# A change to a kernel

A Trainium2 kernel in raw Bass. Each change is traced through the code before it is run; then its result is given, and at the end why.

## The inputs

The reference program's inputs, by name, type and shape:

~~~text
L0_attn_x: float32 [4, 512, 256]
L0_attn_wq_codes: float32 [256, 2048]
L0_attn_wq_scales: float32 [8, 2048]
L0_attn_bq: float32 [2048]
L0_attn_wk_codes: float32 [256, 2048]
L0_attn_wk_scales: float32 [8, 2048]
L0_attn_bk: float32 [2048]
L0_attn_wv_codes: float32 [256, 2048]
L0_attn_wv_scales: float32 [8, 2048]
L0_attn_bv: float32 [2048]
L0_attn_wo_codes: float32 [2048, 256]
L0_attn_wo_scales: float32 [64, 256]
L0_attn_bo: float32 [256]
L0_ffn_W: float32 [256, 256]
L0_ffn_gate_w: float32 [8, 256]
L0_ffn_A: float32 [8, 16, 256]
L0_ffn_B: float32 [8, 256, 16]
L0_c: float32 [4, 256]
L0_wmod: float32 [256, 1536]
~~~

## The kernel

This version passes the check below. Parts that the changes do not touch are left out, as marked.

~~~python
import concourse.bass as bass
from concourse import mybir
from contextlib import ExitStack
def kernel_body(
    nc: bass.Bass,
    x: bass.AP,
    wq_codes: bass.AP,
    wq_scales: bass.AP,
    bq: bass.AP,
    wk_codes: bass.AP,
    wk_scales: bass.AP,
    bk: bass.AP,
# ... lines 13 to 25 left out
):
# ... lines 27 to 31 left out
    B, S, D = x.shape
    FEAT = wq_codes.shape[1]
    HD = 128
    P = 128
    PAIRS = FEAT // (2 * HD)
    PW = 2 * HD
    DC = D // P
    QT = S // P
# ... lines 40 to 42 left out
    SPP = SPB * B
# ... lines 44 to 50 left out
    NT = B * QT
    SCORE_SCALE = float(HD) ** -0.5
    assert D == 256 and S == 512 and ER == P and B == 4
    with ExitStack() as ctx:
# ... lines 55 to 63 left out
        x_nat, x_parts = sb_shared("x_nat", [P, NT, D], [P, 8, S])
        hT_hi = sb("hT_hi", [P, DC, B * S], f32r)
        hT_lo = sb("hT_lo", [P, DC, B * S], f32r)
        z, z_parts = sb_shared("z", [P, 2, QT, D], [P, 4, S])
        y_acc = sb("y_acc", [P, NT, D])
# ... lines 69 to 80 left out
        router_space, router_parts = sb_shared("router_space", [P, 2, 2, PW], [P, 2, S])
# ... lines 82 to 85 left out
        G = P // 32
        pB = sb("pB", [P, 2, G, QT, QT, 32])
        pT32, pT_lo = sb_shared("pT32", [P, 2, G, QT, QT, 32], [P, 2, G, QT, QT, 32])
# ... lines 89 to 91 left out
        o_hi, o_lo = sb("o_hi", [P, S], f32r), sb("o_lo", [P, S], f32r)
# ... lines 93 to 109 left out
        gb_row, gb_parts = sb_shared("gb_row", [P, B, D], [P, 2, S])
# ... lines 111 to 144 left out
        h32 = [u[:, 0:2], u[:, 2:4], chunks(y_acc[:, (B - 1) * QT:B * QT]),
               router_space[:, :, :, :].rearrange("p h t f -> p h (t f)")]
        def halves_of(v):
            return v.rearrange("p t d -> p (t d)").rearrange("p (i s) -> p i s", s=S)
# ... lines 149 to 155 stand in the diff
        def t_lo(pb, i):
            _, v, at = T_AT[pb][i]
            return v[:, at]
        def t_hi(pb, i):
            _, v, at = T_AT[pb][i]
# ... lines 161 to 173 left out
        def bank(name):
            return ctx.enter_context(nc.psum_tensor(name, [P, S], f32))
# ... lines 176 to 186 stand in the diff
        ld_c, c_tr, ld_vec, vec_tr, vec_ok, ld_wmod, ld_wmod2, ld_ffn = (
# ... lines 188 to 214 left out
        q_mm, q_hi_ok, q_ok = sem("q_mm"), sem("q_hi_ok"), sem("q_ok")
        k_mm, k_hi_ok, k_ok = sem("k_mm"), sem("k_hi_ok"), sem("k_ok")
        v_mm, v_hi_ok, v_lo_ok = sem("v_mm"), sem("v_hi_ok"), sem("v_lo_ok")
        s_mm, max_ok, exp_ok, inv_ok = (sem(n) for n in ("s_mm", "max_ok", "exp_ok", "inv_ok"))
        pB_ok, p_hi_ok, p_lo_ok = sem("pB_ok"), sem("p_hi_ok"), sem("p_lo_ok")
        p_land = [sem("p_land_even"), sem("p_land_odd")]
        o_mm, o_hi_ok, o_ok = sem("o_mm"), sem("o_hi_ok"), sem("o_ok")
        y_zero, y_mm, y_ok = sem("y_zero"), sem("y_mm"), sem("y_ok")
# ... lines 223 to 227 left out
        product_mm = {m: sem(f"{m}_product_mm") for m in "qk"}
        kept_ok = {m: sem(f"{m}_kept_ok") for m in "qk"}
        mix_sum, mix_hi, mix_ok = sem("mix_sum"), sem("mix_hi"), sem("mix_ok")
        t_subbed, t_high, t_ok = sem("t_subbed"), sem("t_high"), sem("t_ok")
# ... lines 232 to 240 left out
        def batch_of(s):
            return (s % SPP) // SPB
# ... lines 243 to 260 left out
        def ag_view(b, u):
            return (qv_ps if b else y_ps[0], ky_ps)[u][:, 0:2 * (ER + EXP)].rearrange("p (t n) -> p t n", t=2)
        def v_view(bank):
            return bank[:, :].rearrange("p (t f) -> p t f", t=2)
        def hwT_bank(b):
            return qv_ps
        MOVED = 16 * G * G
# ... lines 268 to 276 stand in the diff
                queue.dma_start(codes[m][:, :, :], rows[:, bass.ds(2 * p, 2), :]).then_inc(ld_w[m], 16)
# ... lines 278 to 302 left out
        def first_scales(m):
            return {"q": o_ps[0], "k": o_ps[1], "v": score_ps[1]}[m][:, :].rearrange("p (c n) -> p c n", c=2)
        mod_banks = (ky_ps, qv_ps)
        half_banks = dict(q=(qv_ps, o_ps[0]), k=(ky_ps, o_ps[1]))
# ... lines 307 to 313 stand in the diff
            sp.dma_start(c_raw[:, :], cond.rearrange("b (c p) -> (b c) p", p=P)).then_inc(ld_c, 16)
            first = x[0].rearrange("(p t) d -> p t d", p=P)
            sp.dma_start(x_nat[:, 0:2], first[:, 0:2]).then_inc(ld_x_first, 16)
            sp.dma_start(x_nat[:, 2:QT], first[:, 2:QT]).then_inc(ld_x[0], 16)
# ... lines 318 to 330 left out
            def pair(p, first=False, last=False):
                for s in range(SPP - 1 if last else SPP):
                    n = SPP * p + s
                    par = s % 2
                    sp.wait_ge(pB_ok, QT * (n + 1))
                    for a in range(G):
                        for g in range(G):
                            sp.dma_start(flat(pT32[32 * g:32 * (g + 1), par, a]),
                                         flat(pB[32 * a:32 * (a + 1), par, g])).then_inc(p_land[par], 16)
                    if last and s == 1:
                        sp.wait_ge(product_mm["k"], products(5, cycle(p, 0) + 1))
                        for b in range(B):
                            load_x(b)
# ... lines 344 to 353 left out
        def _(pool):
# ... lines 355 to 427 left out
            def parts_22(m, p):
                cut = (slice(None), 1, slice(HD, PW))
                both_parts(m, parts_of(m, p) + 3, w32[m][cut], w_hi[m][cut], w_lo[m][cut], one[:, 0:1].to_broadcast([P, HD]))
            def parts_s1(m, p):
                cut = (slice(None), 0, slice(HD, PW))
                both_parts(m, parts_of(m, p) + 4, s_sum(m, 1), w_hi[m][cut], w_lo[m][cut], one[:, 0:1].to_broadcast([P, HD]))
            def parts_s4(m, p):
                i = "qk".index(m)
                both_parts(m, parts_of(m, p) + 5, s_sum(m, 4), s_hi[:, i, 2], s_lo[:, i, 2], one[:, 0:1].to_broadcast([P, HD]))
            def mixed_low(m, src, count):
# ... lines 438 to 445 stand in the diff
                    pool.wait_ge(p_hi_ok, QT * n + kt + 1)
                    pool.tensor_tensor(turned(par, kt, pT_lo), turned(par, kt), split(pT_hi, kt).bitcast(f32),
                                       ALU.subtract).then_inc(p_lo_ok, 1)
# ... lines 449 to 455 left out
            def gate(b):
                pool.wait_ge(y_ok, QT * (SPP * (PAIRS - 1) + SPB * (b + 1)))
# ... lines 458 to 475 left out
            def first_pair():
                for s in range(SPP):
# ... lines 478 to 486 left out
                    elif s == 3:
                        product("v", 1)
                    elif s == 4:
                        product("q", 1)
                        product("k", 1)
                        input_lo(3)
# ... lines 493 to 504 stand in the diff
                    else:
# ... lines 506 to 523 stand in the diff
                                   ALU.subtract).then_inc(w_ok["v"], 1)
            def pair(p, last=False):
                for s in range(SPP):
# ... lines 527 to 551 left out
                    elif s == 3:
                        product("v", p + 1)
# ... lines 554 to 559 stand in the diff
                        parts_1("q", p + 1)
                        parts_1("k", p + 1)
                    elif s == 5:
                        pool.wait_ge(product_mm["k"], products(7, cycle(p, 1) + 1))
                        parts_s23("q", p + 1)
                    elif s == 6:
                        parts_s23("k", p + 1)
                    else:
                        v_weights_low(p)
                        parts_22("q", p + 1)
                        parts_22("k", p + 1)
                        parts_s1("q", p + 1)
                        parts_s1("k", p + 1)
                    if s % 4 in (1, 2):
                        for m in "qk":
                            mixed_low(m, u3 if s % 4 == 1 else u2, mixed)
                    if last and s == 5:
# ... lines 577 to 584 stand in the diff
            def weighted_rows(b):
# ... lines 586 to 595 left out
            pool.tensor_tensor(x_nat[:, rows], y_acc[:, rows], x_nat[:, rows], ALU.add).then_inc(x1_ok, 1)
# ... lines 597 to 601 left out
        def _(act):
# ... lines 603 to 631 left out
            act.activation(hT_hi[:, 1, tokens(0)], h32[0][:, 1], ACT.Copy).then_inc(h0_hi, 1)
            act.wait_ge(vec_tr, 1)
            act.activation(vecT[:, NH:VECS], score_ps[0][:, NH:VECS], ACT.Copy).then_inc(vec_ok, 1)
            act.activation(vecT[:, 0:NH], score_ps[0][:, 0:NH], ACT.Copy, scale=SCORE_SCALE).then_inc(vec_ok, 1)
            act.wait_ge(vec_ok, 2)
            act.activation(bias_now[:, 0:2], bias[:, 0:2, 0:2], ACT.Copy).then_inc(bias_ok, 1)
            act.wait_ge(bias_ok, 1)
            def q_high(count, j, bank=qv_ps):
                act.wait_ge(q_mm, count)
                act.activation(q_hi[:, :], bank[:, :], ACT.Identity, bias=bias_now[:, 0, j:j + 1]).then_inc(q_hi_ok, 1)
            def k_high(count, j, bank=ky_ps):
                act.wait_ge(k_mm, count)
                act.activation(k_hi[:, :], bank[:, :], ACT.Identity, bias=bias_now[:, 1, j:j + 1]).then_inc(k_hi_ok, 1)
            def v_out(count, par, half, bank=v_ps):
                act.wait_ge(v_mm, count)
# ... lines 647 to 655 stand in the diff
                act.wait_ge(product_mm[m], products(1, count))
                act.activation(mix_ps[m][:, :], first_ps[m][:, :], ACT.Copy).then_inc(kept_ok[m], 1)
            def sum_kept(m, i, to, count):
                act.wait_ge(product_mm[m], products(i, count))
                act.activation(to[m], mix_ps[m][:, :], ACT.Copy).then_inc(kept_ok[m], 1)
# ... lines 661 to 668 stand in the diff
            def normalise(b, tiles):
# ... lines 670 to 672 left out
                for t in tiles:
                    act.activation(z[:, b % 2, t], x_nat[:, b * QT + t], ACT.Identity, bias=shift[:, b, t:t + 1],
                                   scale=rstd[:, b, t:t + 1]).then_inc(zin_ok, 1)
            def input_cast(b, c):
                act.wait_ge(h_ev, DC * b + c + 1)
                act.activation(hT_hi[:, c, tokens(b)], h32[b][:, c], ACT.Copy).then_inc(hb_hi, 1)
# ... lines 679 to 708 left out
            def next_bias(p):
                act.wait_ge(k_hi_ok, 4 * p + SPP)
                act.activation(bias_now[:, :], bias[:, 0:2, bass.ds(2 * p + 2, 2)], ACT.Copy).then_inc(bias_ok, 1)
# ... lines 712 to 720 left out
            def v_weights_high(p):
                act.wait_ge(w_prod["v"], p + 2)
                act.activation(w_hi["v"][:, :, :], w32["v"][:, :, :], ACT.Copy).then_inc(w_hi_ok["v"], 1)
# ... lines 724 to 747 stand in the diff
                    if s == 6:
                        act.wait_ge(gate_tr, 1)
                        for i in range(2):
                            act.activation(gate_rows_out[i], o_ps[0][0:B, i * D:(i + 1) * D], ACT.Copy).then_inc(gate_ev, 1)
# ... lines 752 to 756 left out
                    if start:
                        exps(0, 0, range(QT - 1))
                        normalise(1, range(3, QT))
                        v_out(1, 0, 0, ky_ps)
                        exps(0, 0, range(QT - 1, QT))
# ... lines 762 to 769 stand in the diff
                    if s == 3:
                        normalise(3, range(1))
                    if not early:
                        o_high(n - 1)
# ... lines 774 to 789 left out
                    if start:
# ... lines 791 to 793 left out
                        act.activation(hT_hi[:, 1, tokens(1)], h32[1][:, 1], ACT.Copy).then_inc(h1_hi, 1)
                    if s == 1:
                        act.wait_ge(mod2_mm, 1)
# ... lines 797 to 806 stand in the diff
                        next_bias(0)
                    if s < 4:
                        next_weights(0, s)
            def pair(p, last=False):
                for s in range(SPP):
# ... lines 812 to 827 left out
                    if t == 0:
                        exps(n, s, range(3))
                        for m in "qk":
                            sum_kept(m, 6, u2, now)
                        exps(n, s, range(3, QT))
                        o_high(n - 1)
                        for m in "qk":
# ... lines 835 to 841 stand in the diff
                    else:
                        exps(n, s, range(QT))
                        for m in "qk":
                            mixed_high(m, u3 if t == 1 else u2, 2 * now - 2 + t)
                        o_high(n - 1)
                        if last and s == 1:
                            act.wait_ge(ld_ga, 16)
                            act.wait_ge(bo_mm, 1)
                            act.activation(bo_row, first_ps["q"][:, 0:D], ACT.Copy).then_inc(bo_ok, 1)
                        if last and s == 2:
                            act.wait_ge(ffn_tr, 1)
# ... lines 853 to 859 stand in the diff
                        act.wait_ge(ffn_tr, 3)
# ... lines 861 to 866 stand in the diff
                        next_weights(p, s)
                    if last and s == 0:
                        for m in "qk":
                            act.wait_ge(w_ok[m], parts_of(m, PAIRS))
                        act.wait_ge(gate_kept, 16 * 2)
                        act.dma_start(ga_row[:, :], bass.AP(gate_dram.tensor, 0, [[0, P], [2 * D, B], [1, D]])).then_inc(ld_ga, 16)
                        act.wait_ge(w_ok["v"], PAIRS)
                        act.dma_start(w_raw, ffn_w.rearrange("(c p) d -> p c d", p=P)).then_inc(ld_ffn, 16)
                    if last and s == 1:
                        for c in range(O // P):
                            act.dma_start(b_raw[:, c], lora_b[:, c * P:(c + 1) * P, :].rearrange("e p r -> p e r")).then_inc(ld_b, 16)
# ... lines 878 to 884 stand in the diff
            def odds(g):
# ... lines 886 to 888 left out
            def weighted_lora_out(b):
                act.wait_ge(hw_tr, b + 1)
                act.activation(hwT[b], hwT_bank(b)[:, :], ACT.Copy).then_inc(hwT_ok, 1)
            def ffn_input_high(b):
                for c in range(DC):
                    ffn_input_out(b, c, (qv_ps, ky_ps)[c])
            for kt in range(QT):
                act.wait_ge(end_tr, kt + 1)
                act.activation(end_hi[:, 1, kt], end_ps[kt][:, :], ACT.Copy).then_inc(end_hi_ok, 1)
# ... lines 898 to 904 stand in the diff
            ffn_input_high(2)
# ... lines 906 to 915 left out
        def _(dve):
# ... lines 917 to 1010 left out
            def half_low(m, u):
                dve.wait_ge((half_hi, {"q": q_hi_ok, "k": k_hi_ok}[m])[u], (first_half(m), 1)[u])
                hi, lo = {"q": (q_hi, q_lo), "k": (k_hi, k_lo)}[m]
                dve.scalar_tensor_tensor(out=lo[:, half_tokens(u)], in0=half_banks[m][u][:, 0:S // 2],
                                         scalar=bias[:, "qk".index(m), 0:1], in1=hi[:, half_tokens(u)].bitcast(f32), op0=ALU.add,
                                         op1=ALU.subtract).then_inc((half_lo, {"q": q_ok, "k": k_ok}[m])[u], 1)
            def q_low(count, head, bank=qv_ps):
                dve.wait_ge(q_hi_ok, count)
                dve.scalar_tensor_tensor(out=q_lo[:, :], in0=bank[:, :], scalar=bias[:, 0, head], in1=q_hi[:, :].bitcast(f32),
                                         op0=ALU.add, op1=ALU.subtract).then_inc(q_ok, 1)
            def k_low(count, head, bank=ky_ps):
                dve.wait_ge(k_hi_ok, count)
                dve.scalar_tensor_tensor(out=k_lo[:, :], in0=bank[:, :], scalar=bias[:, 1, head], in1=k_hi[:, :].bitcast(f32),
                                         op0=ALU.add, op1=ALU.subtract).then_inc(k_ok, 1)
            def mixed_sum(m, src, i, what, count, head):
                dve.wait_ge(product_mm[m], products(i, count))
                dve.wait_ge(kept_ok[m], kept(what, count))
# ... lines 1028 to 1036 stand in the diff
                dve.tensor_tensor(v_lo[:, par, tiles], v_view(bank), v_hi[:, par, tiles].bitcast(f32),
# ... lines 1038 to 1044 stand in the diff
                    bv_j = bias[:, 2, bass.ds(2 * p + j, 1)]
                    if isinstance(p, int) and p == 0 and j == 0:
# ... lines 1047 to 1080 left out
            def prob_low(n, par, kts):
                for kt in kts:
                    dve.wait_ge(p_hi_ok, QT * n + kt + 1)
                    dve.tensor_tensor(split(end_lo[:, 0], kt), turned(par, kt), split(end_hi[:, 0], kt).bitcast(f32),
                                      ALU.subtract).then_inc(p_lo_dve, 1)
# ... lines 1086 to 1089 left out
            def inverse(n, s):
                dve.wait_ge(exp_ok, QT * (n + 1))
                dve.reciprocal(inv_sum[:, s % 4], row_sum[:, s % 2]).then_inc(inv_ok, 1)
            def turn(p, s, i):
                n = SPP * p + s
                early = isinstance(p, int) and p == 0
                dve.wait_ge(exp_ok, QT * n + i + 1)
                if i == 0 and not (early and s < 2):
# ... lines 1098 to 1114 stand in the diff
                    if start:
                        turn(0, 0, 0)
                        turn(0, 0, 1)
                        v_low(1, 0, 0, ky_ps)
# ... lines 1119 to 1160 left out
                    if not early:
                        y_add(n - 2, batch_of(s - 2), (s - 2) % 4, s % 2 == 0)
                    if s == 3:
# ... lines 1164 to 1187 stand in the diff
                    n = SPP * p + s
                    t, now = s % 4, cycle(p, s // 4) + 1
                    nxt = (s + 1) % SPP
                    for i in range(QT):
                        maximum(n, i)
                    if last and s == SPP - 1:
                        statistics(1)
                        inverse(n, s)
                        o_low(n - 1)
                        prob_low(n - 1, (s - 1) % 2, range(QT))
                        continue
                    if t == 1:
                        for m in "qk":
                            mixed_sum(m, u3, 5, "u3", now, head_at(p, s + 1))
                    elif t == 2:
                        for m in "qk":
                            mixed_sum(m, u2, 3, "u2", now, head_at(p, s + 1))
                    for i in range(QT):
                        turn(p, s, i)
                    inverse(n, s)
# ... lines 1208 to 1228 stand in the diff
            chained = [0]
# ... lines 1230 to 1235 left out
            def router(g):
                batches = GROUPS[g]
                gt = QT * len(batches)
                tiles = slice(batches[0] * QT, batches[0] * QT + gt)
# ... lines 1240 to 1263 left out
                dve.tensor_tensor(wmat[:, tiles], hot1_, hot2_, ALU.add).then_inc(wmat_ok, 1)
# ... lines 1265 to 1270 left out
            def end_low(kt):
                dve.wait_ge(end_hi_ok, kt + 1)
                dve.tensor_tensor(end_lo[:, 1, kt], end_ps[kt][:, :], end_hi[:, 1, kt].bitcast(f32), ALU.subtract).then_inc(p_lo_dve, 1)
            y_add(N - 3, B - 2, 1, False, tiles=range(2))
            end_low(0)
            end_low(1)
            y_add(N - 3, B - 2, 1, False, tiles=range(2, QT))
            end_low(2)
# ... lines 1279 to 1285 stand in the diff
            gate(B - 1)
# ... lines 1287 to 1296 left out
        def _(pe):
# ... lines 1298 to 1366 left out
            def product(dst, m, i, b, first):
                j, pb = "qk".index(m), b // 2
# ... lines 1369 to 1379 left out
            def project_v(b, half, bank=v_ps, tiles=range(2)):
                for t in tiles:
                    first = b * S + (2 * half + t) * P
                    for c in range(DC):
                        cut = (slice(None), c, slice(first, first + P))
                        ins = three(bank[:, t * PW:(t + 1) * PW], (hT_hi[cut], hT_lo[cut]),
                                    (w_hi["v"][:, c], w_lo["v"][:, c]), c == 0, c == DC - 1)
                return ins
# ... lines 1388 to 1395 left out
            def weighted(n, par, vpar, j):
                for kt in range(QT):
                    pe.wait_ge(p_lo_ok, QT * n + kt + 1)
                    cut = (slice(None), vpar, kt, slice(j * HD, (j + 1) * HD))
                    ins = three(o_ps[0][:, :], (v_hi[cut], v_lo[cut]), (pT_hi[:, kt], turned(par, kt, pT_lo)), kt == 0, kt == QT - 1)
                ins.then_inc(o_mm, 1)
# ... lines 1402 to 1451 left out
            def ffn_input(b):
# ... lines 1453 to 1456 left out
                for c in range(DC):
                    if b:
                        pe.wait_ge(ag_ev, QT * (b - 1) + 2 * c + 2)
                    bank = (qv_ps, ky_ps)[c]
# ... lines 1461 to 1494 left out
            def scores(p, s, q_and_k):
                n = SPP * p + s
                first = isinstance(p, int) and p == 0
                for ready, count in q_and_k:
                    pe.wait_ge(ready, count)
                for i in range(QT):
                    if first and s == 0:
                        if i % 2 == 0:
                            pe.wait_ge((half_lo, q_ok)[i // 2], (first_half("q"), 1)[i // 2])
                        if i == 1:
# ... lines 1505 to 1514 stand in the diff
            def out_projection(p, s):
                n = SPP * p + s
                pe.wait_ge(o_ok, n - 1)
                if s == 2:
                    pe.wait_ge(w_ok["o"], 2 * p + 2)
                for t in range(QT):
                    if t == 2:
                        pe.wait_ge(exp_ok, QT * (n + 1))
                    out_project(t, HEADS[(s - 2) % SPP])
            def next_v(p, s):
                next_v_tile(p, s, 0)
                next_v_tile(p, s, 1).then_inc(v_mm, 1)
            def next_v_tile(p, s, t):
                n, nxt = SPP * p + s, (s + 1) % SPP
# ... lines 1529 to 1535 stand in the diff
                pe.wait_ge(v_lo_ok, n - s % 2)
                if not (isinstance(p, int) and p == 0 and s < 3):
                    pe.wait_ge(o_ok, n - 2)
# ... lines 1539 to 1556 stand in the diff
                    n = s
                    nxt = (s + 1) % SPP
                    start = s == 0
                    early = s < 2
                    if start:
                        scores(0, s, ((half_lo, first_half("k")), (k_ok, 1), (vec_ok, 2)))
                        pe.wait_ge(w_ok["v"], 1)
                        project_v(0, 0, ky_ps).then_inc(v_mm, 1)
# ... lines 1565 to 1569 left out
                    if not early:
# ... lines 1571 to 1574 left out
                        weighted_ready(0, s)
                        weighted(n - 2, s % 2, batch_of(s - 2) % 2, HEADS[s - 2])
# ... lines 1577 to 1579 left out
                        modulation_columns(0)
# ... lines 1581 to 1586 stand in the diff
                    if s == 0:
                        pe.wait_ge(w_ok["k"], 2)
                        pe.wait_ge(v_lo_ok, 1)
                    if s == 4:
                        pe.wait_ge(h_ev, DC * B)
                    project(ky_ps, "k", HEADS[nxt], batch_of(nxt)).then_inc(k_mm, 1)
# ... lines 1593 to 1596 left out
                    if start:
# ... lines 1598 to 1609 stand in the diff
                        else:
                            pe.wait_ge(o_ok, n - 1)
                            pe.wait_ge(k_ok, n + 2)
                        transpose_input(INPUT_AT[s])
                    if s == 5:
                        pe.wait_ge(o_ok, n - 1)
                        pe.wait_ge(guard_ok, 1)
                        gate_rows(o_ps[0]).then_inc(gate_tr, 1)
            def pair(p, last=False):
                for s in range(SPP):
                    n = SPP * p + s
                    cy, t = s // 4, s % 4
# ... lines 1622 to 1626 left out
                    if t < 2:
                        scores(p, s, ((q_ok, SPP + 2 * now - 1 + t), (k_ok, SPP + 2 * now - 1 + t)))
                    else:
                        scores(p, s, ((mix_ok, mixes("k", 2 * now - 3 + t)),))
                    if t == 0:
# ... lines 1632 to 1647 stand in the diff
                            pe.wait_ge(exp_ok, QT * n + 2)
                            ffn_lora_weights()
                            ffn_router_weights()
                        next_v_tile(p, s, 1).then_inc(v_mm, 1)
                        out_projection(p, s)
                    elif t < 3:
# ... lines 1654 to 1659 stand in the diff
                        if last and s in (1, 2):
                            pe.wait_ge(exp_ok, QT * n + 1)
# ... lines 1662 to 1682 left out
            N = SPP * PAIRS
# ... lines 1684 to 1742 left out
~~~

## The check

Each version is built for the chip and then run in the instruction-level simulator with its race detector on. The run must end, and the outputs must be finite and agree with the reference within bounds. A version can fail by a data race, a semaphore race, a deadlock, NaN or inf, wrong values, a read of memory that it has not written, or a refusal by the build. The simulator fills memory that was never written with NaN and refuses most reads of bytes that still belong to an earlier tile. The race detector takes semaphore waits and drains, with what follows from them, as order. Queue order serves between TensorE's matmuls and transposes, except in the row-tile case below; on another engine it does not order a compute instruction's write after an earlier compute instruction's read, whatever the distance. It also counts as data races, when nothing orders them, two engines on one PSUM bank and 32-partition quadrant, reads included; two matmuls from different row tiles of one tiling mode into one bank and quadrant; and two Pool instructions in which different Q7 cores both read or both write the same 16 partitions, the cores being counted from each operand's start partition. A wait on an engine's compute instruction covers its earlier compute instructions. Most reads of SBUF or PSUM bytes last written under another tensor's name are refused, padding included.

## Change 1, to the kernel above

~~~diff
--- before.py
+++ after.py
@@ -149,7 +149,10 @@
         from_x, from_z = halves_of(x_nat[:, :, :]), z[:, :, :, :].rearrange("p j t d -> p (j t d)").rearrange("p (i s) -> p i s", s=S)
         from_gb = halves_of(gb_row[:, :, :])
         T_AT = [{1: (from_x, x_parts, 0), 3: (from_x, x_parts, 2), 2: (from_x, x_parts, 4), 4: (from_x, x_parts, 6)},
-                {1: (from_z, z_parts, 0), 3: (from_z, z_parts, 2), 2: (from_gb, gb_parts, 0), 4: (h32[3], router_parts, 0)}]
+                {1: (from_z, z_parts, 0), 3: (from_z, z_parts, 2), 4: (from_gb, gb_parts, 0), 2: (h32[3], router_parts, 0)}]
+        T_SUBBED = {(0, 1): 1, (0, 2): 2, (0, 4): 3, (1, 1): 4, (0, 3): 5, (1, 3): 7, (1, 2): 8, (1, 4): 9}
+        T_DONE = {(0, 2): 1, (0, 4): 2, (0, 3): 3, (0, 1): 4, (1, 1): 5, (1, 2): 6, (1, 3): 7, (1, 4): 8}
+        T_READ_BY = {(0, 1): (0, 2), (0, 2): (0, 4), (1, 1): (1, 2), (1, 3): (1, 4)}
         def t_sum(pb, i):
             v, _, at = T_AT[pb][i]
             return v[:, at]
@@ -176,11 +179,11 @@
         score_ps = [bank(f"score{i}") for i in range(QT)]
         qv_ps, ky_ps = bank("qv"), bank("ky")
         o_ps = [bank("o"), bank("y")]
-        v_ps = score_ps[3]
-        y_ps = [o_ps[1], score_ps[2]]
-        y_end = [score_ps[3], o_ps[0]]
-        end_ps = [*score_ps[0:2], score_ps[3], qv_ps]
-        f_banks = [*score_ps[0:2], *y_ps, score_ps[3], score_ps[0], o_ps[0], ky_ps]
+        v_ps = score_ps[2]
+        y_ps = [o_ps[1], score_ps[3]]
+        y_end = [score_ps[2], o_ps[0]]
+        end_ps = [*score_ps[0:3], qv_ps]
+        f_banks = [*score_ps[0:2], *y_ps, score_ps[2], score_ps[0], o_ps[0], ky_ps]
         mix_ps = dict(q=qv_ps, k=ky_ps)
         first_ps = dict(q=score_ps[0], k=score_ps[1])
         ident_0, ident_ok, iota_ok, half_ok = (sem(n) for n in ("ident_0", "ident_ok", "iota_ok", "half_ok"))
@@ -268,9 +271,13 @@
         def landed(p, s):
             return MOVED * (SPP // 2) * p + MOVED * (s // 2 + 1)
         def flat(v):
-            return v.rearrange("p i k q -> p (i k q)")
+            return v.rearrange("p k i q -> p (k i q)")
         def turned(par, kt, t=None):
-            return (pT32 if t is None else t)[:, par, :, :, kt, :].rearrange("p a i q -> p i a q")
+            return (pT32 if t is None else t)[:, par, :, kt].rearrange("p a i q -> p a (i q)")
+        def in_token_order(v):
+            return v.rearrange("p (a i q) -> p i a q", a=G, i=QT)
+        def by_tile(v):
+            return v.rearrange("p (i a q) -> p i a q", i=QT, a=G)
         def load_weights(queue, m, p):
             if m == "o":
                 rows = CODES[m].rearrange("(h p) d -> p h d", p=P)
@@ -307,7 +314,7 @@
         def half_tokens(u):
             return slice(u * S // 2, (u + 1) * S // 2)
         def split(t, kt):
-            return t[:, kt].rearrange("p (i a q) -> p i a q", i=QT, a=G)
+            return t[:, kt].rearrange("p (a x) -> p a x", a=G)
         block = ctx.enter_context(nc.Block())
         @block.sync
         def _(sp):
@@ -438,8 +445,10 @@
                 pool.wait_ge(mix_hi, mixes(m, count))
                 hi, lo = {"q": (q_hi, q_lo), "k": (k_hi, k_lo)}[m]
                 pool.tensor_tensor(lo[:, :], src[m], hi[:, :].bitcast(f32), ALU.subtract).then_inc(mix_ok, 1)
-            def input_mix_lo(pb, i, count):
-                pool.wait_ge(t_high, count)
+            def input_mix_lo(pb, i):
+                pool.wait_ge(t_high, T_DONE[pb, i])
+                if (pb, i) in T_READ_BY:
+                    pool.wait_ge(t_subbed, T_SUBBED[T_READ_BY[pb, i]])
                 pool.tensor_tensor(t_lo(pb, i), t_sum(pb, i), t_hi(pb, i).bitcast(f32), ALU.subtract).then_inc(t_ok, 1)
             def prob_low(n, par, kts=range(QT)):
                 for kt in kts:
@@ -493,12 +502,8 @@
                     elif s == 5:
                         block_sums("q", 1)
                         block_sums("k", 1)
-                        pool.wait_ge(t_subbed, 4)
-                        input_mix_lo(0, 1, 1)
-                        input_mix_lo(0, 3, 2)
                     elif s == 6:
-                        input_mix_lo(0, 2, 3)
-                        input_mix_lo(0, 4, 4)
+                        input_mix_lo(0, 2)
                         pool.wait_ge(k_mm, SPP)
                         parts_1("q", 1)
                         parts_1("k", 1)
@@ -506,18 +511,14 @@
                         parts_s23("q", 1)
                         parts_s23("k", 1)
                         v_weights_low(0)
-                        parts_22("q", 1)
-                        parts_22("k", 1)
+                        input_mix_lo(0, 4)
                     if s:
                         prob_low(s - 1, (s - 1) % 2)
-                parts_s1("q", 1)
-                parts_s1("k", 1)
-                pool.wait_ge(t_subbed, 8)
-                for i in range(2):
-                    t = (B - 1) * QT + 2 * i
-                    pool.memset(y_acc[:, t:t + 2], 0.0).then_inc(y_zero, 1)
-                for count, i in enumerate((1, 3, 2, 4)):
-                    input_mix_lo(1, i, 5 + count)
+                input_mix_lo(0, 3)
+                for m in "qk":
+                    parts_22(m, 1)
+                for m in "qk":
+                    parts_s1(m, 1)
             def v_weights_low(p):
                 pool.wait_ge(w_hi_ok["v"], p + 2)
                 pool.tensor_tensor(w_lo["v"][:, :, :], w32["v"][:, :, :], w_hi["v"][:, :, :].bitcast(f32),
@@ -554,6 +555,8 @@
                         product("q", p + 1)
                         product("k", p + 1)
                     elif s == 4:
+                        if isinstance(p, int) and p == 1:
+                            input_mix_lo(1, 4)
                         block_sums("q", p + 1)
                         block_sums("k", p + 1)
                         pool.wait_ge(k_mm, SPP + 2 * cycle(p, 1) + 1)
@@ -577,8 +580,12 @@
                         times_gb(0)
                     if not (last and s == SPP - 1):
                         prob_low(n - 1, (s - 1) % 2)
+                    if isinstance(p, int) and p == 1 and s < 4:
+                        for pb, i in (((0, 1),), (), ((1, 1),), ((1, 2), (1, 3)))[s]:
+                            input_mix_lo(pb, i)
             first_pair()
-            with pool.Fori(1, PAIRS - 1) as p:
+            pair(1)
+            with pool.Fori(2, PAIRS - 1) as p:
                 pair(p)
             pair(PAIRS - 1, last=True)
             N = SPP * PAIRS
@@ -647,9 +654,13 @@
                 act.activation(v_hi[:, par, 2 * half:2 * half + 2, :], v_view(bank), ACT.Copy).then_inc(v_hi_ok, 1)
             def o_high(count, bank=o_ps[0]):
                 act.wait_ge(o_mm, count)
-                act.activation(o_hi[:, :], bank[:, :], ACT.Copy).then_inc(o_hi_ok, 1)
+                act.activation(by_tile(o_hi[:, :]), in_token_order(bank[:, :]), ACT.Copy).then_inc(o_hi_ok, 1)
+            def o_high_last(count):
+                act.wait_ge(o_mm, count)
+                act.activation(o_hi[:, :], o_ps[0][:, :], ACT.Copy).then_inc(o_hi_ok, 1)
             def prob_high(par, have, to=pT_hi, kts=range(QT)):
-                act.wait_ge(p_land[par], have)
+                if kts:
+                    act.wait_ge(p_land[par], have)
                 for kt in kts:
                     act.activation(split(to, kt), turned(par, kt), ACT.Copy).then_inc(p_hi_ok, 1)
             def first_copied(m, count):
@@ -661,8 +672,8 @@
             def mixed_high(m, src, count):
                 act.wait_ge(mix_sum, mixes(m, count))
                 act.activation({"q": q_hi, "k": k_hi}[m][:, :], src[m], ACT.Copy).then_inc(mix_hi, 1)
-            def input_mix_hi(pb, i, count):
-                act.wait_ge(t_subbed, count)
+            def input_mix_hi(pb, i):
+                act.wait_ge(t_subbed, T_SUBBED[pb, i])
                 act.activation(t_hi(pb, i), t_sum(pb, i), ACT.Copy).then_inc(t_high, 1)
             def mod_columns(first, count):
                 return o_ps[1][:, first * B:(first + count) * B].rearrange("p (j b) -> p j b", b=B)
@@ -724,24 +735,24 @@
             def first_cycle_step(p, s):
                 n = SPP * p + s
                 made = cycle(p, s // 4) + 1
-                o_high(n - 1)
                 first_copied("q", made + 1)
                 first_copied("k", made + 1)
+                o_high(n - 1)
                 q_high(SPP + 2 * made + 1, 0, first_ps["q"])
                 k_high(SPP + 2 * made + 1, 0, first_ps["k"])
-                prob_and_v(p, s)
-            def prob_and_v(p, s):
+                prob_and_v(p, s, 1)
+            def prob_and_v(p, s, ahead):
                 n = SPP * p + s
                 nxt = (s + 1) % SPP
-                prob_high((s - 1) % 2, landed(p, s - 1), kts=range(2))
+                prob_high((s - 1) % 2, landed(p, s - 1), kts=range(ahead))
                 v_out(n + 2, batch_of(nxt) % 2, nxt % 2)
-                prob_high((s - 1) % 2, landed(p, s - 1), kts=range(2, QT))
+                prob_high((s - 1) % 2, landed(p, s - 1), kts=range(ahead, QT))
             def first_pair():
                 for s in range(SPP):
                     n = s
                     start, early = s == 0, s < 2
                     if not start:
-                        v_out(n + 1, batch_of(s) % 2, s % 2)
+                        v_out(n + 1, batch_of(s) % 2, s % 2, v_ps if s == SPP - 1 else qv_ps)
                     if s - 1 in INPUT_AT:
                         for c in range(DC):
                             input_high(INPUT_AT[s - 1], c, INPUT_BANKS[INPUT_AT[s - 1]][c])
@@ -762,8 +773,7 @@
                     else:
                         exps(n, s, range(QT))
                     if s == SPP - 1:
-                        input_mix_hi(1, 2, 7)
-                        input_mix_hi(1, 4, 8)
+                        input_mix_hi(0, 3)
                         first_cycle_step(0, s)
                         continue
                     made = INPUT_AT[s - 1] if s - 1 in INPUT_AT else None
@@ -797,10 +807,8 @@
                         act.activation(modT[:, GA:CB], mod_columns(0, CB - GA), ACT.Copy).then_inc(mod_ok, 1)
                         act.activation(modT[:, CB:GB], mod_columns(CB - GA, DC), ACT.Copy, bias=1.0).then_inc(mod_ok, 1)
                         act.activation(modT[:, GB:GB + DC], mod_columns(GB - GA, DC), ACT.Copy).then_inc(mod_ok, 1)
-                    if s in (4, 5, 6):
-                        pb, i = ((0, 1), (0, 2), (1, 1))[s - 4]
-                        input_mix_hi(pb, i, 2 * (s - 4) + 1)
-                        input_mix_hi(pb, i + 2, 2 * (s - 4) + 2)
+                    if s in (5, 6):
+                        input_mix_hi(0, (2, 4)[s - 5])
                     if not start:
                         prob_high((s - 1) % 2, landed(0, s - 1))
                     if s == SPP - 2:
@@ -835,7 +843,7 @@
                             sum_kept(m, 7, u3, now)
                         q_high(SPP + 2 * now, 1)
                         k_high(SPP + 2 * now, 1)
-                        prob_and_v(p, s)
+                        prob_and_v(p, s, 0)
                     elif t == 3:
                         exps(n, s, range(QT))
                         first_cycle_step(p, s)
@@ -853,7 +861,7 @@
                             act.wait_ge(w_ok["o"], 2 * PAIRS)
                             act.wait_ge(bv_ok, 2 * PAIRS)
                             act.activation(wT[:, :, :], first_ps["q"][:, :].rearrange("p (c o) -> p c o", c=DC), ACT.Copy).then_inc(ffn_ev, 1)
-                        prob_and_v(p, s)
+                        prob_and_v(p, s, 0)
                     if last and s == 4:
                         act.wait_ge(ffn_tr, 2)
                         act.activation(bT[:, :], first_ps["k"][:, 0:O], ACT.Copy).then_inc(ffn_ev, 1)
@@ -861,6 +869,9 @@
                         act.activation(agT[:, :, :], first_ps["q"][:, 0:DC * (ER + EXP)].rearrange("p (c o) -> p c o", c=DC),
                                        ACT.Copy).then_inc(ffn_ev, 1)
                         act.dma_start(gb_row[:, :], bass.AP(gate_dram.tensor, D, [[0, P], [2 * D, B], [1, D]])).then_inc(ld_gb, 16)
+                    if isinstance(p, int) and p == 1 and s < 4:
+                        for pb, i in (((0, 1),), ((1, 1),), ((1, 2),), ((1, 3), (1, 4)))[s]:
+                            input_mix_hi(pb, i)
                     if s == SPP - 2 and not last:
                         next_bias(p)
                     if not last and s < 4:
@@ -878,7 +889,8 @@
                         act.dma_start(a_raw, lora_a.rearrange("e r d -> (e r) d")).then_inc(ld_ffn, 16)
                         act.dma_start(g_raw, gate_w).then_inc(ld_ffn, 16)
             first_pair()
-            with act.Fori(1, PAIRS - 1) as p:
+            pair(1)
+            with act.Fori(2, PAIRS - 1) as p:
                 pair(p)
             pair(PAIRS - 1, last=True)
             N = SPP * PAIRS
@@ -898,7 +910,7 @@
             o_high(N - 1, ky_ps)
             ffn_normalise(1)
             act.wait_ge(y_mm, DC * (N - 1))
-            o_high(N)
+            o_high_last(N)
             ffn_input_high(1)
             ffn_normalise(2)
             lora_out(1)
@@ -1028,9 +1040,21 @@
                 dve.scalar_tensor_tensor(out=src[m], in0=mix_ps[m][:, :], scalar=bias[:, "qk".index(m), head], in1=src[m],
                                          op0=ALU.add, op1=ALU.add).then_inc(mix_sum, 1)
             def input_mix(pb, i):
-                c0, c1 = ([h32[2 * pb + j][:, c] for j in range(2)] for c in range(DC))
-                a, b_ = {1: (c0[1], c0[0]), 3: (c1[1], c0[1]), 2: (c1[1], t_sum(pb, 1)), 4: (c1[0], t_sum(pb, 2))}[i]
+                (b11, b12), (b21, b22) = ([h32[2 * pb + j][:, c] for j in range(2)] for c in range(DC))
+                if pb == 1 and i == 4:
+                    dve.wait_ge(t_subbed, T_SUBBED[1, 3])
+                    a, b_ = t_sum(1, 4), t_sum(1, 3)
+                else:
+                    if i in (2, 4):
+                        dve.wait_ge(t_subbed, T_SUBBED[pb, {2: 1, 4: 2}[i]])
+                    a, b_ = {1: (b12, b11), 3: (b22, b12), 2: (b22, t_sum(pb, 1)), 4: (b21, t_sum(pb, 2))}[i]
                 dve.tensor_tensor(t_sum(pb, i), a, b_, ALU.subtract).then_inc(t_subbed, 1)
+            def input_mix_ahead():
+                dve.tensor_tensor(t_sum(1, 4), h32[2][:, 1], h32[2][:, 0], ALU.subtract).then_inc(t_subbed, 1)
+                dve.wait_ge(t_subbed, 6)
+                for i in range(2):
+                    t = (B - 1) * QT + 2 * i
+                    dve.memset(y_acc[:, t:t + 2], 0.0).then_inc(y_zero, 1)
             def v_low(count, par, half, bank=v_ps):
                 dve.wait_ge(v_hi_ok, count)
                 tiles = slice(2 * half, 2 * half + 2)
@@ -1038,7 +1062,11 @@
                                   ALU.subtract).then_inc(v_lo_ok, 1)
             def o_low(count, bank=o_ps[0]):
                 dve.wait_ge(o_hi_ok, count)
-                dve.tensor_tensor(o_lo[:, :], bank[:, :], o_hi[:, :].bitcast(f32), ALU.subtract).then_inc(o_ok, 1)
+                dve.tensor_tensor(by_tile(o_lo[:, :]), in_token_order(bank[:, :]), by_tile(o_hi[:, :]).bitcast(f32),
+                                  ALU.subtract).then_inc(o_ok, 1)
+            def o_low_last(count):
+                dve.wait_ge(o_hi_ok, count)
+                dve.tensor_tensor(o_lo[:, :], o_ps[0][:, :], o_hi[:, :].bitcast(f32), ALU.subtract).then_inc(o_ok, 1)
             def bv_through_wo(p, heads=range(2)):
                 dve.wait_ge(w_prod["o"], p + 1)
                 for j in heads:
@@ -1098,17 +1126,17 @@
                     dve.wait_ge(p_land[s % 2], landed(p, s - 2))
                 if i == QT - 1 and not (early and s < 2):
                     dve.wait_ge(o_mm, n - 1)
-                dve.transpose(pB[:, s % 2, :, i].rearrange("p g k q -> p k g q"),
+                dve.transpose(pB[:, s % 2, :, :, i].rearrange("p g k q -> p k g q"),
                               prob[:, i].rearrange("p (k g q) -> p k g q", k=QT, g=G)).then_inc(pB_ok, 1)
             def first_pair():
                 for s in range(SPP):
                     n = s
                     start, early = s == 0, s < 2
                     if not early:
-                        v_low(n + 1, batch_of(s) % 2, s % 2)
+                        v_low(n + 1, batch_of(s) % 2, s % 2, v_ps if s == SPP - 1 else qv_ps)
                     maximum(n, 0)
                     if s == 1:
-                        v_low(n + 1, batch_of(s) % 2, s % 2)
+                        v_low(n + 1, batch_of(s) % 2, s % 2, qv_ps)
                     maximum(n, 1)
                     maximum(n, 2)
                     maximum(n, 3)
@@ -1164,24 +1192,18 @@
                         dve.wait_ge(zin_ok, QT)
                         dve.wait_ge(h_ev, DC * 2)
                         input_mix(0, 1)
-                        input_mix(0, 3)
                     elif s == 4:
                         dve.wait_ge(zin_ok, QT * (B - 1))
-                        dve.wait_ge(t_subbed, 2)
                         input_mix(0, 2)
-                        dve.wait_ge(t_subbed, 3)
+                    elif s == 5:
                         input_mix(0, 4)
-                    elif s == 5:
                         dve.wait_ge(h_tr, DC * B)
                         dve.wait_ge(h_ev, DC * B)
                         input_mix(1, 1)
-                        input_mix(1, 3)
                     elif s == 6:
+                        input_mix(0, 3)
                         dve.wait_ge(h_lo, DC * B)
-                        dve.wait_ge(t_subbed, 6)
-                        input_mix(1, 2)
-                        dve.wait_ge(t_subbed, 7)
-                        input_mix(1, 4)
+                        input_mix_ahead()
                 v_low(SPP + 1, 0, 0)
             def pair(p, last=False):
                 for s in range(SPP):
@@ -1208,21 +1230,24 @@
                     if s == 0:
                         bv_through_wo(p)
                     o_low(n - 1)
+                    if isinstance(p, int) and p == 1 and 1 <= s < 4:
+                        input_mix(1, (3, 2, 4)[s - 1])
                     if t == 0:
                         q_low(SPP + 2 * now, head_at(p, s + 1))
                         k_low(SPP + 2 * now, head_at(p, s + 1))
                     elif t == 3:
                         q_low(SPP + 2 * now + 1, head_at(p, s + 1), first_ps["q"])
                         k_low(SPP + 2 * now + 1, head_at(p, s + 1), first_ps["k"])
+                    v_low(n + 2, batch_of(nxt) % 2, nxt % 2)
                     y_add(n - 2, batch_of(s - 2), (s - 2) % 4, False)
-                    v_low(n + 2, batch_of(nxt) % 2, nxt % 2)
                     if last and s in (4, 6):
                         attended((s - 4) // 2)
                     if last and s == 4:
                         statistics(0)
             first_pair()
             dve.wait_ge(y_zero, 2)
-            with dve.Fori(1, PAIRS - 1) as p:
+            pair(1)
+            with dve.Fori(2, PAIRS - 1) as p:
                 pair(p)
             pair(PAIRS - 1, last=True)
             N = SPP * PAIRS
@@ -1279,7 +1304,7 @@
             end_low(3)
             o_low(N - 1, ky_ps)
             y_add(N - 2, B - 1, 2, False)
-            o_low(N)
+            o_low_last(N)
             dve.wait_ge(x1_ok, 3)
             statistics(2)
             y_add(N - 1, B - 1, 3, False, y_end)
@@ -1505,10 +1530,10 @@
                             pe.wait_ge(w_prod["v"], 1)
                     else:
                         pe.wait_ge(exp_ok, QT * (n - 1) + i + 1)
-                        if i == 2 and not (first and s < 3):
+                        if i == 2 and not (first and s < SPP - 1):
+                            pe.wait_ge(v_lo_ok, n + 1)
+                        if i == 3 and not (first and s < 3):
                             pe.wait_ge(y_ok, QT * (n - 2))
-                        if i == 3:
-                            pe.wait_ge(v_lo_ok, n + 1)
                     cut = (slice(None), slice(i * P, (i + 1) * P))
                     three(score_ps[i][:, :], (q_hi[cut], q_lo[cut]), (k_hi[:, :], k_lo[:, :]),
                           True, True).then_inc(s_mm, 1)
@@ -1529,7 +1554,7 @@
                 if t == 0:
                     if s == SPP - 1:
                         pe.wait_ge(w_ok["v"], p + 2)
-                    pe.wait_ge(exp_ok, QT * (n + 1))
+                    pe.wait_ge(exp_ok, QT * n + 3)
                 return project_v(batch_of(nxt), nxt % 2, tiles=range(t, t + 1))
             def weighted_ready(p, s):
                 n = SPP * p + s
@@ -1539,18 +1564,17 @@
             def first_outputs(p, s):
                 n, made = SPP * p + s, cycle(p, s // 4) + 2
                 b, j = batch_of((s + 1) % SPP), HEADS[(s - 2) % SPP]
-                weighted_ready(p, s)
-                weighted(n - 2, s % 2, batch_of(s - 2) % 2, j)
                 for i, m in enumerate("qk"):
                     if s == SPP - 1:
                         pe.wait_ge(w_ok[m], parts_of(m, p + 1) + 1)
                     pe.wait_ge(exp_ok, QT * n + i + 1)
                     product(first_ps[m], m, 1, b, True).then_inc(product_mm[m], 1)
-                next_v_tile(p, s, 0)
+                weighted_ready(p, s)
+                weighted(n - 2, s % 2, batch_of(s - 2) % 2, j)
                 for m, done in (("q", q_mm), ("k", k_mm)):
                     pe.wait_ge(kept_ok[m], kept("copy", made))
                     product(first_ps[m], m, 2, b, False).then_inc(done, 1)
-                next_v_tile(p, s, 1).then_inc(v_mm, 1)
+                next_v(p, s)
                 out_projection(p, s)
             def first_pair():
                 for s in range(SPP):
@@ -1581,6 +1605,8 @@
                     pe.wait_ge(h_lo, DC * (batch_of(nxt) + 1))
                     if s == 0:
                         pe.wait_ge(w_ok["q"], 2)
+                    else:
+                        pe.wait_ge(v_lo_ok, n + 1)
                     project(qv_ps, "q", HEADS[nxt], batch_of(nxt)).then_inc(q_mm, 1)
                     if s == 1:
                         modulation_columns(1)
@@ -1598,12 +1624,16 @@
                         transpose_input(1)
                     if s == 1:
                         modulation_columns(2)
-                        pe.wait_ge(exp_ok, QT * (n + 1))
-                        project_v(batch_of(nxt), nxt % 2, tiles=range(1))
+                    if s < 6:
+                        pe.wait_ge(q_ok, n + 2)
+                    if s == 1:
+                        project_v(batch_of(nxt), nxt % 2, qv_ps, range(1))
                         modulation_columns(3).then_inc(mod2_mm, 1)
-                        project_v(batch_of(nxt), nxt % 2, tiles=range(1, 2)).then_inc(v_mm, 1)
+                        project_v(batch_of(nxt), nxt % 2, qv_ps, range(1, 2)).then_inc(v_mm, 1)
+                    elif s == 6:
+                        next_v(0, s)
                     else:
-                        next_v(0, s)
+                        project_v(batch_of(nxt), nxt % 2, qv_ps).then_inc(v_mm, 1)
                     if s in INPUT_AT:
                         if s == 1:
                             pe.wait_ge(mod_ok, 7)
@@ -1632,16 +1662,18 @@
                         for m in "qk":
                             pe.wait_ge(kept_ok[m], kept("copy", now))
                             pe.wait_ge(w_ok[m], parts_of(m, p) + 2)
-                            pe.wait_ge(t_ok, 4 * cy + 4)
+                            pe.wait_ge(t_ok, T_DONE[cy, 2])
                             product(mix_ps[m], m, 6, b, False).then_inc(product_mm[m], 1)
                         weighted_ready(p, s)
                         weighted(n - 2, s % 2, batch_of(s - 2) % 2, j)
                         for m in "qk":
                             pe.wait_ge(kept_ok[m], kept("u2", now))
+                            pe.wait_ge(t_ok, T_DONE[cy, 3])
                             product(mix_ps[m], m, 7, b, False).then_inc(product_mm[m], 1)
                         next_v_tile(p, s, 0)
                         for m, done in (("q", q_mm), ("k", k_mm)):
                             pe.wait_ge(kept_ok[m], kept("u3", now))
+                            pe.wait_ge(t_ok, T_DONE[cy, 4])
                             pe.wait_ge(w_ok[m], parts_of(m, p) + 3)
                             product(mix_ps[m], m, 4, b, False).then_inc(done, 1)
                         if last and s == 4:
@@ -1654,6 +1686,8 @@
                         i = (5, 3)[t - 1]
                         for m in "qk":
                             pe.wait_ge(w_ok[m], parts_of(m, p) + 3 + t)
+                            if t == 1:
+                                pe.wait_ge(t_ok, T_DONE[cy, 1])
                             product(mix_ps[m], m, i, b, t == 1).then_inc(product_mm[m], 1)
                         weighted_ready(p, s)
                         weighted(n - 2, s % 2, batch_of(s - 2) % 2, j)
~~~

### Trace

1. Inventory by hunk.
- `T_AT[1]`: i=4 moves to gb_row/gb_parts, i=2 to router_space/router_parts. Tables T_SUBBED, T_DONE, T_READ_BY appear.
- Banks: v_ps score3→score2, y_ps[1] score2→score3; y_end, end_ps, f_banks follow.
- Layout: flat, turned, split; new in_token_order, by_tile; transpose output `pB[:, s % 2, :, :, i]`.
- Pool: input_mix_lo uses the tables and moves; the y_acc memset leaves; pair(1) is peeled.
- ACT: o_high reorders; o_high_last; prob_and_v takes `ahead`; first_cycle_step reordered; v_out reads qv_ps; input_mix_hi moves; peel.
- DVE: input_mix algebra, input_mix_ahead with memset, o_low/o_low_last, v_low before y_add, peel.
- PE: score waits swapped, next_v_tile wait, first_outputs order, first-pair v into qv_ps, t_ok waits.

2. Is the algebra right? The comprehension runs c outside, j inside, so for pb=1: b11=h32[2][:,0], b12=h32[3][:,0], b21=h32[2][:,1], b22=h32[3][:,1]. The earlier definitions give T1=b12−b11, T3=b22−b12, T2=b22−T1, T4=b21−T2. The new T4 is (b21−b11)−(b22−b12), the same value. T2 overwrites b12, but T3 is taken at pair 1 s=1 and T2 at s=2. T4's ahead half no longer needs h32[2], so y_acc may be zeroed.

3. Counts of t_subbed. DVE issues (0,1) at s=3, (0,2) s=4, (0,4) and (1,1) s=5, (0,3) and ahead s=6, then (1,3), (1,2), (1,4) in pair 1 at s=1,2,3: values 1,2,3,4,5,6,7,8,9. T_SUBBED agrees, 6 being the ahead write.
- ACT order: (0,2) s=5, (0,4) s=6, (0,3) s=7, then (0,1), (1,1), (1,2), (1,3)+(1,4): 1..8.
- Pool order: s=6, s=7, end of the first pair, then pair 1 s=0, s=2, s=3 (two), s=4: the same 1..8. T_DONE serves both.

4. Same-engine hazards on DVE. `(1,2)` writes b12, which (1,3) read; its own wait is only `T_SUBBED[1, 1]` = 4. Is the read of (1,3) ordered? After (1,3) at n=9 comes `v_low(n + 2)`, giving v_lo_ok 11. PE scores at n=10 wait `v_lo_ok, n + 1` = 11 before tile 2, and DVE's maximum of that tile precedes (1,2). A wait covers earlier instructions, so the write is ordered. (1,4) in place waits t_subbed 7, which covers 6. The memset waits 6, and h_lo covers the Pool reads of h32[2].

5. Shared bytes. t_lo lies over t_sum under another name. (0,1) lo waits until (0,2) has read (2), (0,2) until (0,4) (3), (1,1) until (1,2) (8), (1,3) until (1,4) (9). T2 no longer feeds T4 in pb=1, so `T_READ_BY` needs no (1,2) entry. t_hi(1,2) sits on b22, and ACT writes it after t_subbed 8, when both readers are done. u is overwritten only in pair 1, after ACT waited t_subbed 5 for (0,3), the last reader of h32[0:2].

6. gb_row in the last pair. Product 4 reads T4 there at s=4. ACT reloads gb_row after `act.wait_ge(ffn_tr, 3)`; on PE the router transposes follow product 4. The DMA is ordered. x_nat reload waits product 5, the last use of pb 0's parts.

7. PE consumers. s=0 waits 1 (T2), 3 (T3), 2 (T4); s=1 waits 4 (T1). s=4 waits 6,7,8; s=5 waits 5. Could this lock? Pool reaches 3 before parts_22 at the end of the first pair, with t_high 3 raised by ACT before its first_cycle_step. Pool's (0,1) waits for the end of ACT's s=0; that needs PE's v_mm of s=0, which needs only t_ok 1 to 3 and parts_22. At s=3 ACT finishes after v_mm; PE's s=3 needs no new t_ok. Pool then gives 6, 7 and, at s=4, 8 before PE completes s=4. No cycle.

8. Layout. pB is now (par,g,k,i,q); the DMA flattens (k,i,q) on both sides. turned gives [p,a,128] at kt, and split gives the same shape from pT_hi. Weighted output columns are in (a,i,q) order. `in_token_order` reads i,a,q and `by_tile` writes i,a,q: [P,4,4,32] on all operands. ACT and DVE may read PSUM fp32 here, and DVE has one PSUM input. At the end, end slot 0 uses turned/split and goes through o_high(N-1)/o_low(N-1); slot 1 comes from end_ps in plain order and goes through the `_last` forms. Consistent.

9. Score banks in steady state. next_v_tile writes score2 after `exp_ok, QT * n + 3`, tiles 0..2 consumed. The next scores tile 2 waits v_lo_ok n+1. out_project t≥2 writes score3 after exp_ok QT*(n+1), and tile 3 waits y_ok QT*(n-2). At n=3 that is 4, the count after the first y_add. v_low before y_add suits this order.

10. First pair on qv_ps. s=0: q goes to qv, then q_ok 2, then v, v_mm 2. s=1: v_lo_ok 2 precedes q; DVE does v_low(2) after maximum(1,0), which is already issued by scores. s=5: v_mm 7, read at s=6 from qv. s=6: next_v to score2, v_mm 8, read at s=7 with v_ps; scores(7) tile 2 waits v_lo_ok 8. ACT's copy into mix_ps q at s=7 follows product_mm, which follows q_ok 8. No two engines meet on the bank. INPUT_BANKS is left out; the wait on o_ok and k_ok before transpose_input points to o and ky, but the lines are not shown.

11. Reordering on ACT. pT_hi is rewritten by prob_high(n-1) only after o_high(n-1) waits weighted(n-2), still true in first_cycle_step. With ahead=0, v_out waits v_mm, which needs p_lo of n-2 only. Product 1 before weighted waits parts_1; Pool raises it at s=6 after k_mm 8. DVE y_zero is waited before pair(1).

12. Peeling. pair(1) with an int differs from the Fori body only by the guarded inserts. PE and SP keep Fori(1, …) and wait on monotone counts. PAIRS comes from FEAT; it must exceed 2 for the guard to miss the last pair.

13. Weighing. No printed line leads to a failure. The riskiest new access is DVE's T2 write over b12, closed by the scores wait on v_lo_ok n+1. Remaining risk lies in left-out first-pair bank choices and the left-out last-step waits for score2/score3. The forecast is a pass.

Verdict before the run: it passes the check (chance of passing: 77 in 100).

### Result

The version passed the check. It also gave the right result on a Trainium2 chip.

## Why change 1 passed

A near version failed with a data race:

~~~text
RaceCondition: Single-core race (core 0)
WRITE(x_nat_parts) without proper synchronization with prior op READ(x_nat) which is DVE instruction #160, but this WRITE is only synchronized with DVE instructions through #145.
Prior Instruction I-3063 : DVE TensorTensor wait:S[t_subbed]>=2 out=[dt.float32@x_nat_set+3072:[[4096, 128], [1, 512]]] in=[dt.float32@u_set+512:[[2048, 128], [1, 512]], dt.float32@x_nat_set+2048:[[4096, 128], [1, 512]]] op=AluOpType.subtract  update:S[t_subbed]++1
[cut]
~~~

From that version to this one (the hunks that bear on the fault; 8 others are left out):

~~~diff
--- before.py
+++ after.py
@@ -152,5 +152,6 @@
                 {1: (from_z, z_parts, 0), 3: (from_z, z_parts, 2), 4: (from_gb, gb_parts, 0), 2: (h32[3], router_parts, 0)}]
         T_SUBBED = {(0, 1): 1, (0, 2): 2, (0, 4): 3, (1, 1): 4, (0, 3): 5, (1, 3): 7, (1, 2): 8, (1, 4): 9}
-        T_DONE = {(0, 2): 1, (0, 4): 2, (0, 3): 3, (0, 1): 4, (1, 1): 5, (1, 3): 6, (1, 2): 7, (1, 4): 8}
+        T_DONE = {(0, 2): 1, (0, 4): 2, (0, 3): 3, (0, 1): 4, (1, 1): 5, (1, 2): 6, (1, 3): 7, (1, 4): 8}
+        T_READ_BY = {(0, 1): (0, 2), (0, 2): (0, 4), (1, 1): (1, 2), (1, 3): (1, 4)}
         def t_sum(pb, i):
             v, _, at = T_AT[pb][i]
@@ -447,4 +448,6 @@
             def input_mix_lo(pb, i):
                 pool.wait_ge(t_high, T_DONE[pb, i])
+                if (pb, i) in T_READ_BY:
+                    pool.wait_ge(t_subbed, T_SUBBED[T_READ_BY[pb, i]])
                 pool.tensor_tensor(t_lo(pb, i), t_sum(pb, i), t_hi(pb, i).bitcast(f32), ALU.subtract).then_inc(t_ok, 1)
             def prob_low(n, par, kts=range(QT)):
~~~

The easiest break is the low part of a mix written over the sum it comes from. `t_sum(pb, i)` and `t_lo(pb, i)` name the same bytes, and DVE still needs some sums as inputs. `input_mix(0, 4)` reads `t_sum(0, 2)`. The message shows this read: DVE #160 takes `x_nat_set+2048` (slot 4), writes `x_nat_set+3072` (slot 6) and waits for `t_subbed` 2.

In the near version `input_mix_lo` waited only for `t_high`. Count 1 follows ACT's `input_mix_hi(0, 2)`, which needs `t_subbed` 2, so it covers the production of T2 but not DVE's later read. That fits "only synchronized with DVE instructions through #145". The writer is cut from the message; it is likely Pool's `input_mix_lo(0, 2)`.

This version adds `pool.wait_ge(t_subbed, T_SUBBED[T_READ_BY[pb, i]])`. For (0, 2) the table gives (0, 4), count 3, which #160 itself raises. (0, 1) waits for 2, (1, 1) for 8 and (1, 3) for 9. In this version the (1, 4) low part stands at `s == 4` of pair 1. The rule comes from the check and the message: a write by another engine needs a semaphore path from the earlier read. The chip run of the passing version agrees; the near version on a chip is not run.

The trace in hindsight. The forecast was right. Step 5 decided it: it gives the four waits as 2, 3, 8 and 9, and the tables confirm them. The near run shows the (0, 2) entry is needed; the other three entries taken out singly are not run. Steps 3 and 7 recount correctly: `t_subbed` runs 1 to 9, and `t_high` and `t_ok` both run 1 to 8 in one order. Step 4's count of 11 at n=10 also holds. Step 5's place for `t_hi`, step 6's last use of the parts, step 10's banks and step 12's unchanged PE and SP loops rest on left-out lines. The pass settles step 7's deadlock doubt, and in the simulator the bank doubts left open in steps 10 and 13.

To carry over. When a split writes its low part over a sum that another engine also reads later, check that the writer waits for that reader's own increment or for one that covers it, not only for the sum's production and the high part.
